# A change to a kernel

A Trainium2 kernel in raw Bass. Each change is traced through the code before it is run; then its result is given, and at the end why.

## The inputs

The reference program's inputs, by name, type and shape:

~~~text
L0_attn_x: float32 [2, 512, 256]
L0_attn_w_qkv: float32 [768, 256]
L0_attn_w_out: float32 [256, 256]
L0_ffn_Wg: float32 [16, 256]
L0_ffn_W1: float32 [16, 176, 256]
L0_ffn_W3: float32 [16, 176, 256]
L0_ffn_W2: float32 [16, 256, 176]
L0_ffn_Ws1: float32 [352, 256]
L0_ffn_Ws3: float32 [352, 256]
L0_ffn_Ws2: float32 [256, 352]
L0_c: float32 [2, 256]
L0_wmod: float32 [256, 1536]
L1_attn_Wq: float32 [256, 256]
L1_attn_bq: float32 [256]
L1_attn_Wk: float32 [16, 256]
L1_attn_bk: float32 [16]
L1_attn_Wv: float32 [16, 256]
L1_attn_bv: float32 [16]
L1_attn_Wo: float32 [256, 256]
L1_attn_bo: float32 [256]
L1_ffn_w12: float32 [8, 256, 256]
L1_ffn_w3: float32 [8, 256, 128]
L1_ffn_router_w: float32 [8, 256]
L1_ffn_expert_bias: float32 [8]
L1_ffn_sw1: float32 [1024, 256]
L1_ffn_sw2: float32 [1024, 256]
L1_ffn_sw3: float32 [256, 1024]
L1_c: float32 [2, 256]
L1_wmod: float32 [256, 1536]
~~~

## The kernel

This version passes the check below. Parts that the changes do not touch are left out, as marked.

~~~python
from contextlib import ExitStack
import numpy as np
import concourse.bass as bass
from concourse import mybir
F32 = mybir.dt.float32
F32R = mybir.dt.float32r
I32 = mybir.dt.int32
ACT = mybir.ActivationFunctionType
ALU = mybir.AluOpType
X = mybir.AxisListType.X
P = 128
B, S, D = 2, 512, 256
KC = D // P
NT = S // P
H, DH = 16, 16
# ... lines 16 to 28 stand in the diff
TILES = [-(-(EXPERTS[l] * INTER[l] + SHARED[l]) // P) for l in range(2)]
TW = 2 * D + D
SELK = 64
SELW = TW + P
ONES_ROW = 48
RSQRT_MAGIC = float(0x5F3759DF)
def build(nc, io, out):
    ctx = ExitStack()
    with ctx:
        def sb(name, shape, dt=F32):
            return ctx.enter_context(nc.sbuf_tensor(name, shape, dt))
# ... lines 40 to 54 stand in the diff
        ct = sb("ct", [P, 2, KC, B])
        sc = sb("sc", [P, 2, KC, B])
# ... lines 57 to 63 left out
        wqkv = [sb(f"wqkv_{n}", [P, KC, 3 * D], F32R) for n in ("hi", "lo")]
        wout = [[sb(f"wout{l}_{n}", [P, KC, D], F32R) for n in ("hi", "lo")] for l in range(2)]
        wq1 = [sb(f"wq1_{n}", [P, KC, D], F32R) for n in ("hi", "lo")]
# ... lines 67 to 80 left out
        hF = sb("hF", [P, KC, B, S])
# ... lines 82 to 100 stand in the diff
        ez = sb("ez", [P, NT, 16])
# ... lines 102 to 107 left out
        cparts = sb("cparts", [P, B, NT, SELK])
        cT = sb("cT", [SELK, B, S], F32R)
        fw = [sb(f"fw_raw{s}", [P, SELW]) for s in range(2)]
        fwR = [[sb(f"fw{s}_{n}", [P, TW], F32R) for n in ("hi", "lo")] for s in range(2)]
# ... lines 112 to 120 stand in the diff
        consts = sem("consts")
        split = sem("split")
        pool_order = sem("pool_order")
        dve_order = sem("dve_order")
        act_order = sem("act_order")
        sc_done = sem("sc_done")
        scb_done = sem("scb_done")
        mod_ps = sem("mod_ps")
        modT_taken = sem("modT_taken")
        gate_taken = sem("gate_taken")
        xn_ready = sem("xn_ready")
        xt_ready = sem("xt_ready")
        h_ready = sem("h_ready")
        hi_ready = sem("hi_ready")
        hl_ready = sem("hl_ready")
        proj = sem("proj")
        qhi = sem("qhi")
        qlo = sem("qlo")
# ... lines 139 to 145 stand in the diff
        oT_hi = sem("oT_hi")
        oT_lo = sem("oT_lo")
        y_ps = sem("y_ps")
        x_new = sem("x_new")
        lg_ps = sem("lg_ps")
        z_ready = sem("z_ready")
        ez_ready = sem("ez_ready")
        cp_ready = sem("cp_ready")
        cT_ps = sem("cT_ps")
        cT_ready = sem("cT_ready")
        out_written = sem("out_written")
# ... lines 157 to 170 stand in the diff
                sp.dma_start(dst, src).then_inc(loaded[name], 16)
            load("ct", ct[:, :, :, :], io["ct"])
            load("x0", x[:, 0, :, :], io["x"][0:S, :].rearrange("(t p) d -> p t d", p=P))
# ... lines 174 to 188 left out
            load("ebias", ebias[:, :], io["ebias"].partition_broadcast(P))
# ... lines 190 to 221 stand in the diff
                sp.dma_start(fw[s][:, :], io[f"ffn{l}"][bass.ds(i, 1), :, :].rearrange("a p n -> (a p) n"))\
                    .then_inc(ff[l][f"w{s}"], 16)
            def load_ffn_all(l):
# ... lines 225 to 229 left out
                if TILES[l] % 2:
# ... lines 231 to 267 stand in the diff
                sp.dma_start(out[b * S:(b + 1) * S, :].rearrange("(t p) d -> p t d", p=P), x[:, b, :, :])\
                    .then_inc(out_written, 16)
            sp.wait_ge(out_written, 16 * B)
        @block.gpsimd
        def _(pool):
            order = [0]
            def then(ins):
                order[0] += 1
                ins.then_inc(pool_order, 1)
                pool.wait_ge(pool_order, order[0])
# ... lines 278 to 299 stand in the diff
                if not (isinstance(p, int) and p == 0):
                    pool.wait_ge(f["w2"], 2 * (2 * p + s - 1))
                nc.gpsimd.tensor_tensor(fsel[s][:, :], fw[s][0:SELK, TW:SELW], zeroR[0:SELK, :].bitcast(F32), ALU.add)
                nc.gpsimd.tensor_copy(fwR[s][0][:, :], fw[s][:, 0:TW]).then_inc(f["hi_w"], 1)
# ... lines 304 to 317 left out
        def _(pe):
            def ge(s, value):
                if not (isinstance(value, int) and value <= 0):
                    pe.wait_ge(s, value)
# ... lines 322 to 330 left out
            for l in range(2):
                pe.wait_ge(loaded[f"wmod{l}"], 16)
                for j in range(8):
                    col = (0, 1, 3, 4)[j // 2] * D + (j % 2) * P
# ... lines 335 to 340 left out
                for g in range(2):
                    for b in range(B):
                        col = (2, 5)[g] * D
# ... lines 344 to 360 left out
            for b in range(B):
                pe.wait_ge(hl_ready, 2 * b + 2)
                pe.wait_ge(split, 1)
                for m in range(4):
                    if b == 0:
                        pe.wait_ge(gate_taken, 4)
                    else:
                        pe.wait_ge(qlo, m + 1)
                    product(PS[:, m, :], lambda a, c: wqkv[a][:, c, m * P:(m + 1) * P],
                            lambda a, c: hR[a][:, c, b, :], KC).then_inc(proj, 1)
                for t in range(NT):
                    ins = product(PS[:, 4 + 2 * b + t // 2, (t % 2) * D:(t % 2 + 1) * D],
                                  lambda a, c: hR[a][:, c, b, t * P:(t + 1) * P],
# ... lines 374 to 479 stand in the diff
                for b in range(B):
# ... lines 481 to 493 left out
            def router(l):
                E = EXPERTS[l]
# ... lines 496 to 509 left out
            def ffn(l):
# ... lines 511 to 534 left out
                def pair(p):
                    for s in range(2):
                        up(p, s, 0)
                        if s == 1:
                            down(p, 0, 1)
                        elif not (isinstance(p, int) and p == 0):
                            down(p - 1, 1, 1)
                        up(p, s, 1)
                        down(p, s, 0)
# ... lines 544 to 563 left out
            for b in range(B):
# ... lines 565 to 575 left out
                for t in range(NT):
                    for c in range(KC):
                        ins = nc.tensor.matmul(PS[:, 3, t * DH:(t + 1) * DH], hF[:, c, b, t * P:(t + 1) * P],
                                               wkv1[:, c, DH:2 * DH], start=c == 0, stop=c == KC - 1)
# ... lines 580 to 586 stand in the diff
            ffn(1)
        @block.scalar
        def _(act):
            def ge(s, value):
                if not (isinstance(value, int) and value <= 0):
                    act.wait_ge(s, value)
            act.wait_ge(loaded["ct"], 16)
            nc.scalar.activation(sc[:, :, :, :], ct[:, :, :, :], ACT.Silu).then_inc(sc_done, 1)
            for l in range(2):
                act.wait_ge(mod_ps, 2 * l + 2)
                for g in range(2):
                    nc.scalar.activation(gate[:, l, g, :, :].rearrange("p b d -> p (b d)"), PS[:, 2 * l + g, :],
                                         ACT.Copy, scale=2.0).then_inc(gate_taken, 1)
            def norm_high(n):
                for b in range(B):
                    for c in range(KC):
                        act.wait_ge(h_ready, 2 * (2 * n + b) + c + 1)
# ... lines 604 to 668 stand in the diff
                        act.wait_ge(y_ps, 4 * l + 2)
                    for c in range(KC):
                        act.wait_ge(oT_ps, 4 * l + 2 * b + c + 1)
                        nc.scalar.activation(oTR[0][:, c, :], PS[:, 2 * b + c, :], ACT.Copy).then_inc(oT_hi, 1)
            def combine(l):
                for b in range(B):
                    act.wait_ge(cT_ps, 2 * l + b + 1)
                    nc.scalar.activation(cT[:, b, :], PS[0:SELK, 2 * b + 1, :], ACT.Copy).then_inc(cT_ready, 1)
            def ffn(l):
# ... lines 678 to 686 left out
                def pair(p):
                    for s in range(2):
                        for b in range(B):
                            unit(p, s, b)
# ... lines 691 to 698 left out
            for b in range(B):
                act.wait_ge(z_ready, b + 1)
                nc.scalar.activation(ez[:, :, :], lg[:, :, :], ACT.Exp).then_inc(ez_ready, 1)
# ... lines 702 to 706 left out
            nc.scalar.activation(bqs[:, :], bq[:, :], ACT.Copy, scale=SCALE).then_inc(act_order, 1)
            act.wait_ge(act_order, 1)
# ... lines 709 to 715 stand in the diff
                        .then_inc(qF_ready, 1)
                act.wait_ge(proj, 6 * B + 4 * b + 3)
                nc.scalar.activation(qF[0:DH, 2, :], PS[0:DH, 2, :], ACT.Identity, bias=bk[:, :]).then_inc(qF_ready, 1)
                for m in range(3):
# ... lines 720 to 726 stand in the diff
                act.wait_ge(lg_ps, B + b + 1)
# ... lines 728 to 735 left out
        def _(dve):
            order = [0]
            def then(ins):
                order[0] += 1
                ins.then_inc(dve_order, 1)
                dve.wait_ge(dve_order, order[0])
            def ge(s, value):
                if not (isinstance(value, int) and value <= 0):
                    dve.wait_ge(s, value)
            tt, ts, stt = nc.vector.tensor_tensor, nc.vector.tensor_scalar, nc.vector.scalar_tensor_tensor
# ... lines 746 to 786 left out
            def modulation():
                dve.wait_ge(mod_ps, 3)
# ... lines 789 to 794 left out
            for b in range(B):
                for m in range(4):
                    dve.wait_ge(qhi, 4 * b + m + 1)
                    stt(qkR[1][:, m, :], PS[:, m, :], SCALE if m < 2 else 1.0, qkR[0][:, m, :].bitcast(F32),
                        ALU.mult, ALU.subtract).then_inc(qlo, 1)
            g = gate[:, :, :, :, :].rearrange("p l g b d -> p (l g b d)")
            dve.wait_ge(gate_taken, 4)
# ... lines 802 to 869 stand in the diff
                    dve.wait_ge(done, count(i))
# ... lines 871 to 898 left out
            def combine_parts(b, c, E):
                then(nc.vector.tensor_copy(cR[:, :, 0:E], c))
                hi = cR[:, :, 0:E].bitcast(F32)
                nc.vector.tensor_copy(cparts[:, b, :, 0:E], hi)
                tt(cparts[:, b, :, 16:16 + E], c, hi, ALU.subtract).then_inc(cp_ready, 1)
            def router0():
                E, G = EXPERTS[0], 4
# ... lines 906 to 928 left out
            def router1():
                E = EXPERTS[1]
# ... lines 931 to 942 left out
            def ffn(l):
                f = ff[l]
                def unit(p, s, b):
# ... lines 946 to 953 left out
                    tt(hidR[b][1], hid[b], hidR[b][0].bitcast(F32), ALU.subtract).then_inc(f["lo"], 1)
                def pair(p):
                    for s in range(2):
                        for b in range(B):
                            unit(p, s, b)
# ... lines 959 to 969 left out
            ffn(0)
# ... lines 971 to 977 stand in the diff
                    dve.wait_ge(qhi, 4 * B + 3 * b + m + 1)
                    tt(qkR[1][0:rows, m, :], qF[0:rows, m, :], qkR[0][0:rows, m, :].bitcast(F32), ALU.subtract)\
                        .then_inc(qlo, 1)
                dve.wait_ge(proj, 6 * B + 4 * b + 4)
                tt(V1[:, :, b, 0:DH], PS[:, 3, 0:NT * DH].rearrange("p (t d) -> p t d", d=DH),
                   bv[:, :].unsqueeze(1).to_broadcast([P, NT, DH]), ALU.add).then_inc(v1_taken, 1)
# ... lines 984 to 988 left out
def shape_tables():
    q = np.arange(P)[:, None]
    c = np.arange(KEYS0)[None, :]
    band = (c >= q) & (c <= q + WIN)
# ... lines 993 to 999 stand in the diff
    for l in range(2):
        s = np.zeros((TILES[l], P, P), np.float32)
        for row in range(EXPERTS[l] * INTER[l] + SHARED[l]):
# ... lines 1003 to 1047 left out
~~~

## The check

Each version is built for the chip and then run in the instruction-level simulator with its race detector on. The run must end, and the outputs must be finite and agree with the reference within bounds. A version can fail by a data race, a semaphore race, a deadlock, NaN or inf, wrong values, a read of memory that it has not written, or a refusal by the build. The simulator fills memory that was never written with NaN and refuses most reads of bytes that still belong to an earlier tile.

## Change 1, to the kernel above

~~~diff
--- before.py
+++ after.py
@@ -16,13 +16,23 @@
 UNITS = B * H
 WIN = 64
 KEYS0 = P + WIN
-NEG = -1.0e30
+NEG = -2.0 ** 100
 EPS = 1e-5
 SCALE = DH ** -0.5
 VW = DH + 1
+ROWS = 4 * DH
+ROWSM = ROWS + 2
+SLOTS = 4
+QUADS = UNITS // SLOTS
+BQ = QUADS // B
+QP = 2 * P
 WIDTH1 = [2 * P, 2 * P, 3 * P, 4 * P]
 BANK1 = [(0, 0), (0, 2 * P), (1, 0), (2, 0)]
-BLOCKS1 = [(qt, kb) for qt in range(NT) for kb in range(qt + 1)]
+ORDER1 = [[0, 1, 3, 2], [2, 0, 1, 3]]
+SPAN1 = sum((NT - kb) * P for kb in range(NT))
+START1 = [{kb: sum((NT - j) * P for j in order[:i]) for i, kb in enumerate(order)} for order in ORDER1]
+CUT1 = [4 * P, 6 * P]
+FIRST1 = [1, 2]
 EXPERTS = [16, 8]
 INTER = [176, 128]
 SHARED = [352, 1024]
@@ -40,15 +50,18 @@
         def sem(name):
             return ctx.enter_context(nc.semaphore(name))
         PS = ctx.enter_context(nc.psum_tensor("PS", [P, 8, 512], F32))
-        qk0_scr = nc.dram_tensor("qk0_scr", [UNITS, 2, DH, 2, S], F32, kind="Internal").ap()
-        q1_scr = nc.dram_tensor("q1_scr", [UNITS, 2, DH, S], F32, kind="Internal").ap()
+        qk0_scr = nc.dram_tensor("qk0_scr", [UNITS, ROWS, 2, S], F32, kind="Internal").ap()
+        q1_scr = nc.dram_tensor("q1_scr", [UNITS, ROWS, S], F32, kind="Internal").ap()
         k1_scr = nc.dram_tensor("k1_scr", [B, 2, DH, S], F32, kind="Internal").ap()
+        mx_scr = [nc.dram_tensor(f"mx{l}_scr", [UNITS, 2, S], F32, kind="Internal").ap() for l in range(2)]
         x = sb("x", [P, B, NT, D])
         ident = sb("ident", [P, P])
         identR = sb("identR", [P, P], F32R)
-        maskR = sb("maskR", [P, 2 * KEYS0 + 2 * P], F32R)
+        maskR = sb("maskR", [P, 3 * KEYS0 + 3 * P], F32R)
         mask0 = [maskR[:, KEYS0:2 * KEYS0], maskR[:, 0:KEYS0]]
-        mask1 = maskR[:, 2 * KEYS0:]
+        mask0T = maskR[:, 2 * KEYS0:3 * KEYS0]
+        mask1 = maskR[:, 3 * KEYS0:3 * KEYS0 + 2 * P]
+        mask1T = maskR[:, 3 * KEYS0 + 2 * P:]
         zeroR = sb("zeroR", [P, P], F32R)
         tri = sb("tri", [P, 16, 16])
         rowvalid = sb("rowvalid", [P, 1])
@@ -82,19 +95,17 @@
         hR = [sb(f"h_{n}", [P, KC, B, S], F32R) for n in ("hi", "lo")]
         qkR = [sb(f"qk_{n}", [P, 4, S], F32R) for n in ("hi", "lo")]
         qF = w_raw[:, :, :].rearrange("p k n -> p (k n)").rearrange("p (m t) -> p m t", t=S)
-        qk = [sb(f"qk_slot{s}", [64, 2 * S + WIN], F32R) for s in range(2)]
-        k1 = sb("k1", [64, B, S], F32R)
+        qk = [sb(f"qk_slot{s}", [ROWSM, 2 * S + WIN], F32R) for s in range(SLOTS)]
+        k1 = sb("k1", [ROWSM, B, S], F32R)
         V = sb("V", [P, NT, UNITS, VW])
         V1 = sb("V1", [P, NT, B, VW])
-        mx = [sb(f"mx{s}", [P, NT]) for s in range(2)]
-        sh = [sb(f"sh{s}", [P, NT, KEYS0]) for s in range(2)]
-        W1SUM = sum(WIDTH1)
-        OFF1 = [sum(WIDTH1[:i]) for i in range(NT)]
-        pr = [sb(f"pr{s}", [P, W1SUM]) for s in range(2)]
+        nmx = sb("nmx", [P, UNITS * NT])
+        mxT = [sb(f"mxT_{n}", [H * NT, B, P], F32R) for n in ("hi", "lo")]
+        pr = [sb(f"pr{s}", [P, SPAN1]) for s in range(2)]
         scb = pr[0][:, 0:2 * KC * B * P].rearrange("p (n q) -> p n q", q=P)
-        pT = [sb(f"pT{s}", [P, 10, P]) for s in range(2)]
         rden = [sb(f"rden{s}", [P, NT]) for s in range(2)]
         o_nat = sb("o_nat", [P, NT, UNITS, DH])
+        mask_raw = o_nat[:, :, :, :].rearrange("p t u d -> p (t u d)")[:, 0:3 * KEYS0 + 3 * P]
         oTR = [w[:, :, :].rearrange("p k n -> p (k n)")[:, 0:KC * S].rearrange("p (c t) -> p c t", t=S) for w in wqkv]
         ytmp = xn
         lg = sb("lg", [P, NT, 16])
@@ -112,9 +123,8 @@
         fsel = [sb(f"fsel{s}", [SELK, P], F32R) for s in range(2)]
         gact = [pr[b][:, 0:S] for b in range(B)]
         gu = [pr[b][:, S:2 * S] for b in range(B)]
-        hid = [sh[b][:, :, :].rearrange("p t k -> p (t k)")[:, 0:S] for b in range(B)]
+        hid = [o_nat[:, :, :, :].rearrange("p t u d -> p (t u d)")[:, b * S:(b + 1) * S] for b in range(B)]
         hidR = [[qkR[a][:, b, :] for a in range(2)] for b in range(B)]
-        mask_raw = fw[0][:, 0:2 * KEYS0 + 2 * P]
         in_names = ["ct", "wmod0", "wmod1", "x0", "x1", "wqkv", "ident", "mask", "tri", "rowvalid", "wout0", "wq1",
                     "wkv1", "wout1", "wg0", "wg1", "bq", "bk", "bv", "bo", "ebias"]
         loaded = {n: sem(f"ld_{n}") for n in in_names}
@@ -139,7 +149,9 @@
         v_taken = sem("v_taken")
         v1_taken = sem("v1_taken")
         qF_ready = sem("qF_ready")
-        scr_written = sem("scr_written")
+        scr0_written = [sem(f"scr0_written{m}") for m in range(4)]
+        scr1_written = sem("scr1_written")
+        pr_zero = sem("pr_zero")
         k1_loaded = sem("k1_loaded")
         o_all = sem("o_all")
         oT_ps = sem("oT_ps")
@@ -157,14 +169,12 @@
         at = []
         for l in range(2):
             at.append({n: sem(f"at{l}_{n}") for n in (
-                "qk0", "qk1", "s", "sh", "nb", "p", "pt", "pts", "ptd", "o", "rd", "od")})
+                "qk0", "qk1", "qk2", "qk3", "s", "mxd", "mt", "mhi", "mlo", "mw0", "mw1", "st", "p", "o", "rd", "od")})
         ff = []
         for l in range(2):
             ff.append({n: sem(f"ff{l}_{n}") for n in (
                 "w0", "w1", "hi_w", "split", "g", "u", "c", "silu", "gu", "hid", "hi", "lo", "w2")})
         block = ctx.enter_context(nc.Block())
-        def pairs(count):
-            return count // 2
         @block.sync
         def _(sp):
             def load(name, dst, src):
@@ -190,32 +200,64 @@
             for n, (name, w) in enumerate((("wout0", D), ("wq1", D), ("wout1", D))):
                 sp.wait_ge(split, n + 1)
                 load(name, w_raw[:, :, 0:w], io[name].rearrange("k p n -> p k n"))
+            PLACES = (((0, 3), (1, 2)), ((0, 2), (1, 3)))
             for b in range(B):
                 for m in range(4):
-                    heads = qk0_scr[b * H + 8 * (m % 2):b * H + 8 * (m % 2) + 8, :, :, m // 2, :]
-                    for p, done in ((0, qhi), (1, qlo)):
+                    u = b * H + 8 * (m % 2)
+                    for part, done in ((0, qhi), (1, qlo)):
                         sp.wait_ge(done, 4 * b + m + 1)
-                        sp.dma_start(heads[:, p, :, :], qkR[p][:, m, :].bitcast(F32)).then_inc(scr_written, 16)
-            def load_qk0(n, s):
-                if not (isinstance(n, int) and n == 0):
-                    sp.wait_ge(at[0]["s"], 2 * n + s - 1)
-                u = 2 * n + s
-                both = qk0_scr[bass.ds(u, 1), :, :, :, :].rearrange("u l r a t -> (u l r) a t")
-                lo = qk0_scr[bass.ds(u, 1), 1, :, 0, :].rearrange("u r t -> (u r) t")
-                hi = qk0_scr[bass.ds(u, 1), 0, :, 0, :].rearrange("u r t -> (u r) t")
-                arrived = at[0][f"qk{s}"]
-                q, k = qk[s][:, 0:S].bitcast(F32), qk[s][:, S + WIN:].bitcast(F32)
-                sp.dma_start(q[0:32, :], both[:, 0, :]).then_inc(arrived, 16)
-                sp.dma_start(q[32:48, :], lo).then_inc(arrived, 16)
-                sp.dma_start(q[48:64, :], hi).then_inc(arrived, 16)
-                sp.dma_start(k[0:32, :], both[:, 1, :]).then_inc(arrived, 16)
-                sp.dma_start(k[32:64, :], both[:, 1, :]).then_inc(arrived, 16)
-            sp.wait_ge(scr_written, 16 * 8 * B)
-            for s in range(2):
-                load_qk0(0, s)
-            with sp.Fori(1, UNITS // 2) as n:
-                for s in range(2):
-                    load_qk0(n, s)
+                        for row in PLACES[m // 2][part]:
+                            sp.dma_start(qk0_scr[u:u + 8, row * DH:(row + 1) * DH, m // 2, :],
+                                         qkR[part][:, m, :].bitcast(F32)).then_inc(scr0_written[m], 16)
+            def load_scores(l, g, s):
+                per = (1, 3)[l]
+                if not (isinstance(g, int) and g == 0):
+                    sp.wait_ge(at[l]["s"], per * (4 * g + s - 3))
+                load_rows(l, 4 * g + s, s)
+            def load_rows(l, u, s):
+                if l == 0:
+                    dst = qk[s][0:ROWS, :].bitcast(F32)
+                    src = qk0_scr[bass.ds(u, 1), :, :, :].rearrange("u r a t -> (u r) a t")
+                    both = bass.AP(dst.tensor, dst.offset, [dst.ap[0], [S + WIN, 2], [1, S]])
+                    sp.dma_start(both, src).then_inc(at[l][f"qk{s}"], 16)
+                else:
+                    sp.dma_start(qk[s][0:ROWS, 0:S].bitcast(F32),
+                                 q1_scr[bass.ds(u, 1), :, :].rearrange("u r t -> (u r) t")).then_inc(at[l][f"qk{s}"], 16)
+            def load_keys_major(l, g, s):
+                per = (1, 2)[l]
+                if isinstance(g, int) and g == 0:
+                    sp.wait_ge(at[l]["s"], (1, 3)[l] * (UNITS - 3 + s))
+                else:
+                    sp.wait_ge(at[l]["st"], per * (4 * g + s - 3))
+                u = 4 * g + s
+                load_rows(l, u, s)
+                sp.dma_start(qk[s][ROWS:ROWSM, 0:S].bitcast(F32),
+                             mx_scr[l][bass.ds(u, 1), :, :].rearrange("u r t -> (u r) t")).then_inc(at[l][f"qk{s}"], 16)
+            def load_attention(l):
+                for s in range(SLOTS):
+                    load_scores(l, 0, s)
+                with sp.Fori(1, BQ) as g:
+                    for s in range(SLOTS):
+                        load_scores(l, g, s)
+                if l == 0:
+                    for m in range(4):
+                        sp.wait_ge(scr0_written[m], 16 * 4 * B)
+                with sp.Fori(BQ, QUADS) as g:
+                    for s in range(SLOTS):
+                        load_scores(l, g, s)
+                sp.wait_ge(at[l]["mw0"], 16 * 2)
+                for s in range(SLOTS):
+                    load_keys_major(l, 0, s)
+                with sp.Fori(1, BQ) as g:
+                    for s in range(SLOTS):
+                        load_keys_major(l, g, s)
+                sp.wait_ge(at[l]["mw1"], 16 * 2)
+                with sp.Fori(BQ, QUADS) as g:
+                    for s in range(SLOTS):
+                        load_keys_major(l, g, s)
+            for m in range(4):
+                sp.wait_ge(scr0_written[m], 16 * 4)
+            load_attention(0)
             def load_ffn(l, p, s, i):
                 if not (isinstance(p, int) and p == 0):
                     sp.wait_ge(ff[l]["split"], 2 * p + s - 1)
@@ -231,37 +273,21 @@
                     load_ffn(l, TILES[l] // 2, 0, TILES[l] - 1)
             load_ffn_all(0)
             for b in range(B):
-                for p, done in ((0, qhi), (1, qlo)):
+                for part, done in ((0, qhi), (1, qlo)):
                     sp.wait_ge(done, 4 * B + 3 * b + 3)
                     for c in range(KC):
-                        sp.dma_start(q1_scr[b * H + 8 * c:b * H + 8 * c + 8, p, :, :],
-                                     qkR[p][:, c, :].bitcast(F32))\
-                            .then_inc(scr_written, 16)
-                    sp.dma_start(k1_scr[b, p, :, :], qkR[p][0:DH, 2, :].bitcast(F32)).then_inc(scr_written, 16)
-            sp.wait_ge(scr_written, 16 * (8 * B + 6 * B))
+                        u = b * H + 8 * c
+                        for row in PLACES[0][part]:
+                            sp.dma_start(q1_scr[u:u + 8, row * DH:(row + 1) * DH, :], qkR[part][:, c, :].bitcast(F32))\
+                                .then_inc(scr1_written, 16)
+                    sp.dma_start(k1_scr[b, part, :, :], qkR[part][0:DH, 2, :].bitcast(F32)).then_inc(scr1_written, 16)
+            sp.wait_ge(scr1_written, 16 * 10 * B)
             for b in range(B):
                 for r in range(2):
                     sp.dma_start(k1[32 * r:32 * r + 32, b, :].bitcast(F32),
                                  k1_scr[b, :, :, :].rearrange("l r t -> (l r) t")).then_inc(k1_loaded, 16)
-            def load_q1(n, s):
-                if not (isinstance(n, int) and n == 0):
-                    sp.wait_ge(at[1]["s"], 3 * (2 * n + s - 1))
-                else:
-                    sp.wait_ge(at[0]["s"], UNITS)
-                u = 2 * n + s
-                arrived = at[1][f"qk{s}"]
-                q = qk[s][:, 0:S].bitcast(F32)
-                sp.dma_start(q[0:32, :], q1_scr[bass.ds(u, 1), :, :, :].rearrange("u l r t -> (u l r) t"))\
-                    .then_inc(arrived, 16)
-                sp.dma_start(q[32:48, :], q1_scr[bass.ds(u, 1), 1, :, :].rearrange("u r t -> (u r) t"))\
-                    .then_inc(arrived, 16)
-                sp.dma_start(q[48:64, :], q1_scr[bass.ds(u, 1), 0, :, :].rearrange("u r t -> (u r) t"))\
-                    .then_inc(arrived, 16)
-            for s in range(2):
-                load_q1(0, s)
-            with sp.Fori(1, UNITS // 2) as n:
-                for s in range(2):
-                    load_q1(n, s)
+            sp.wait_ge(at[0]["st"], UNITS)
+            load_attention(1)
             load_ffn_all(1)
             for b in range(B):
                 sp.wait_ge(x_new, 3 * B + b + 1)
@@ -278,22 +304,29 @@
             nc.gpsimd.memset(cparts[:, :, :, :], 0.0).then_inc(consts, 1)
             nc.gpsimd.memset(V[:, :, :, :], 1.0).then_inc(consts, 1)
             nc.gpsimd.memset(V1[:, :, :, :], 1.0).then_inc(consts, 1)
-            for s in range(2):
-                nc.gpsimd.memset(pT[s][:, :, :], 0.0).then_inc(consts, 1)
+            for s in range(SLOTS):
                 nc.gpsimd.memset(qk[s][:, :].bitcast(F32), 0.0).then_inc(consts, 1)
             nc.gpsimd.memset(zeroR[:, :].bitcast(F32), 0.0).then_inc(consts, 1)
+            pool.wait_ge(consts, 8)
+            nc.gpsimd.memset(cparts[:, :, :, ONES_ROW:ONES_ROW + 1], 1.0).then_inc(consts, 1)
             pool.wait_ge(loaded["ident"], 16)
             nc.gpsimd.tensor_copy(identR[:, :], ident[:, :]).then_inc(consts, 1)
             pool.wait_ge(loaded["mask"], 16)
             nc.gpsimd.tensor_copy(maskR[:, :], mask_raw).then_inc(consts, 1)
-            pool.wait_ge(consts, 10)
-            nc.gpsimd.memset(cparts[:, :, :, ONES_ROW:ONES_ROW + 1], 1.0).then_inc(consts, 1)
+            for i, rows in enumerate([k1[ROWS:ROWSM, :, :]] + [qk[s][ROWS:ROWSM, S + WIN:] for s in range(SLOTS)]):
+                pool.wait_ge(consts, 11 + i)
+                nc.gpsimd.memset(rows.bitcast(F32), 1.0).then_inc(consts, 1)
+            pool.wait_ge(consts, 16)
             for name, pair, w in (("wqkv", wqkv, 3 * D), ("wout0", wout[0], D), ("wq1", wq1, D),
                                   ("wout1", wout[1], D)):
                 pool.wait_ge(loaded[name], 16)
                 then(nc.gpsimd.tensor_copy(pair[0][:, :, :], w_raw[:, :, 0:w]))
                 nc.gpsimd.tensor_tensor(pair[1][:, :, :], w_raw[:, :, 0:w], pair[0][:, :, :].bitcast(F32),
                                         ALU.subtract).then_inc(split, 1)
+            pool.wait_ge(mod_ps, 4)
+            for s in range(2):
+                nc.gpsimd.memset(pr[s][:, 0:NT * QP].rearrange("p (t k) -> p t k", k=QP)[:, :, KEYS0:], 0.0)\
+                    .then_inc(pr_zero, 1)
             def split_tile(l, p, s):
                 f = ff[l]
                 pool.wait_ge(f[f"w{s}"], 16 * (p + 1))
@@ -374,106 +407,113 @@
                                   lambda a, c: wqkv[a][:, c, 2 * D:3 * D], KC)
                     if t % 2:
                         ins.then_inc(proj, 1)
-            def scores0(n, s):
-                a = at[0]
-                ge(a[f"qk{s}"], 16 * 5 * (n + 1))
-                ge(a["sh"], 2 * n + s - 1)
-                for t in range(NT):
-                    dst = PS[:, 2 * s + t // 2, (t % 2) * KEYS0:(t % 2 + 1) * KEYS0]
-                    nc.tensor.matmul(dst, identR[:, :], mask0[t == 0], start=True, stop=False)
-                    ins = nc.tensor.matmul(dst, qk[s][:, t * P:(t + 1) * P],
-                                           qk[s][:, S + t * P:S + t * P + KEYS0], start=False, stop=True)
-                ins.then_inc(a["s"], 1)
-            def transposes0(n, s):
-                a = at[0]
-                u = 2 * n + s
-                ge(a["p"], u + 1)
-                ge(a["pts"], u)
-                for t in range(NT):
-                    p = pr[s][:, t * KEYS0:(t + 1) * KEYS0]
-                    if t:
-                        nc.tensor.transpose(PS[0:WIN, 5, t * P:(t + 1) * P], p[:, 0:WIN], ident[:, :])
-                    ins = nc.tensor.transpose(PS[:, 4, t * P:(t + 1) * P], p[:, WIN:], ident[:, :])
-                ins.then_inc(a["pt"], 1)
-            def values0(n, s):
-                a = at[0]
-                u = 2 * n + s
-                ge(a["pts"], u + 1)
+            def scores(l, g, s, b):
+                a = at[l]
+                u = 4 * g + s
+                ge(a[f"qk{s}"], 16 * (g + 1))
+                if l == 0:
+                    ge(a["mxd"], u - 1)
+                    for t in range(NT):
+                        dst = PS[:, 2 * (s % 2) + t // 2, (t % 2) * KEYS0:(t % 2 + 1) * KEYS0]
+                        nc.tensor.matmul(dst, qk[s][0:ROWS, t * P:(t + 1) * P],
+                                         qk[s][0:ROWS, S + t * P:S + t * P + KEYS0], start=True, stop=False)
+                        ins = nc.tensor.matmul(dst, identR[:, :], mask0[t == 0], start=False, stop=True)
+                    ins.then_inc(a["s"], 1)
+                    return
+                ge(a["mxd"], 3 * (u - 1))
+                for qt in range(NT):
+                    bank, col = BANK1[qt]
+                    bank += 3 * (s % 2)
+                    diagonal = WIDTH1[qt] - qt * P
+                    nc.tensor.matmul(PS[:, bank, col:col + WIDTH1[qt]], qk[s][0:ROWS, qt * P:(qt + 1) * P],
+                                     k1[0:ROWS, b, 0:WIDTH1[qt]], start=True, stop=True)
+                    ins = nc.tensor.matmul(PS[:, bank, col + qt * P:col + WIDTH1[qt]], identR[:, :],
+                                           mask1[:, 0:diagonal], start=False, stop=True, skip_group_check=True)
+                    if qt:
+                        ins.then_inc(a["s"], 1)
+            def max_rows(l, b):
+                a = at[l]
+                pe.wait_ge(a["mxd"], (1, 3)[l] * H * (b + 1))
+                if b:
+                    pe.wait_ge(a["mlo"], 1)
+                nc.tensor.transpose(PS[0:H * NT, 6, 0:P], nmx[:, b * H * NT:(b + 1) * H * NT], ident[:, :])\
+                    .then_inc(a["mt"], 1)
+            def keys_major(l, g, s, b):
+                a = at[l]
+                u = 4 * g + s
+                ge(a[f"qk{s}"], 16 * QUADS + 32 * (g + 1))
+                if l == 0:
+                    ge(a["p"], u - 1)
+                    for kb in range(NT):
+                        dst = PS[:, 2 * (s % 2) + kb // 2, (kb % 2) * KEYS0:(kb % 2 + 1) * KEYS0]
+                        nc.tensor.matmul(dst, qk[s][:, S + WIN + kb * P:S + WIN + (kb + 1) * P],
+                                         qk[s][:, kb * P:kb * P + KEYS0], start=True, stop=False)
+                        ins = nc.tensor.matmul(dst, identR[:, :], mask0T, start=False, stop=True)
+                    ins.then_inc(a["st"], 1)
+                    return
+                h = s % 2
+                for i, kb in enumerate(ORDER1[h]):
+                    if i in (0, FIRST1[h]):
+                        ge(a["p"], 2 * (u - 2) + (1 if i == 0 else 2))
+                    col = h * SPAN1 + START1[h][kb]
+                    n = (NT - kb) * P
+                    bank, col = col // S, col % S
+                    nc.tensor.matmul(PS[:, bank, col:col + n], k1[:, b, kb * P:(kb + 1) * P], qk[s][:, kb * P:S],
+                                     start=True, stop=True)
+                    ins = nc.tensor.matmul(PS[:, bank, col:col + P], identR[:, :], mask1T, start=False, stop=True,
+                                           skip_group_check=True)
+                    if i in (FIRST1[h] - 1, NT - 1):
+                        ins.then_inc(a["st"], 1)
+            def values(l, g, s, b):
+                a = at[l]
+                u = 4 * g + s
+                h = s % 2
+                ge(a["p"], (l + 1) * (u + 1))
                 ge(a["od"], u - 1)
                 for t in range(NT):
-                    dst = PS[:, 6 + s, t * VW:(t + 1) * VW]
-                    ins = nc.tensor.matmul(dst, pT[s][:, t, :], V[:, t, bass.ds(u, 1), :].rearrange("p a w -> p (a w)"),
-                                           start=True, stop=t == 0)
-                    if t:
-                        ins = nc.tensor.matmul(dst, pT[s][:, NT + t, :],
-                                               V[:, t - 1, bass.ds(u, 1), :].rearrange("p a w -> p (a w)"),
-                                               start=False, stop=True)
+                    dst = PS[:, 6 + h, t * VW:(t + 1) * VW]
+                    if l == 0:
+                        blocks = [(t, t * QP)] + [(t - 1, (t - 1) * QP + P)] * (t > 0)
+                    else:
+                        blocks = [(kb, START1[h][kb] + (t - kb) * P) for kb in range(t + 1)]
+                    for i, (kb, col) in enumerate(blocks):
+                        v = V1[:, kb, b, :] if l else V[:, kb, bass.ds(u, 1), :].rearrange("p a w -> p (a w)")
+                        ins = nc.tensor.matmul(dst, pr[h][:, col:col + P], v, start=i == 0, stop=i == len(blocks) - 1)
                 ins.then_inc(a["o"], 1)
-            def scores1(n, s):
-                a = at[1]
-                u = 2 * n + s
-                b = n // (H // 2)
-                ge(a[f"qk{s}"], 16 * 3 * (n + 1))
-                for qt in range(NT):
-                    bank, col = BANK1[qt]
-                    if qt != 1:
-                        ge(a["p"], 4 * (u - 1) + (2, 0, 3, 4)[qt])
-                    dst = PS[:, bank, col:col + WIDTH1[qt]]
-                    diagonal = WIDTH1[qt] - qt * P
-                    nc.tensor.matmul(PS[:, bank, col + qt * P:col + WIDTH1[qt]], identR[:, :],
-                                     mask1[:, 0:diagonal], start=True, stop=True)
-                    ins = nc.tensor.matmul(dst, qk[s][:, qt * P:(qt + 1) * P],
-                                           k1[:, bass.ds(b, 1), 0:WIDTH1[qt]].rearrange("p a w -> p (a w)"),
-                                           start=False, stop=True, skip_group_check=True)
-                    if qt:
-                        ins.then_inc(a["s"], 1)
-            def transposes1(n, s):
-                a = at[1]
-                u = 2 * n + s
-                ge(a["p"], 4 * u + 4)
-                for i, (qt, kb) in enumerate(BLOCKS1):
-                    if i == 0:
-                        ge(a["pts"], u)
-                    if i == 4:
-                        ge(a["ptd"], u)
-                    ins = nc.tensor.transpose(PS[:, 3 + i // 4, (i % 4) * P:(i % 4 + 1) * P],
-                                              pr[s][:, OFF1[qt] + kb * P:OFF1[qt] + (kb + 1) * P], ident[:, :])
-                    if i in (3, 9):
-                        ins.then_inc(a["pt"], 1)
-            def values1(n, s):
-                a = at[1]
-                u = 2 * n + s
-                b = n // (H // 2)
-                ge(a["pts"], u + 1)
-                ge(a["ptd"], u + 1)
-                ge(a["od"], u - 1)
-                for i, (qt, kb) in enumerate(BLOCKS1):
-                    ins = nc.tensor.matmul(PS[:, 6 + s, qt * VW:(qt + 1) * VW], pT[s][:, i, :],
-                                           V1[:, kb, bass.ds(b, 1), :].rearrange("p a w -> p (a w)"),
-                                           start=kb == 0, stop=kb == qt)
-                ins.then_inc(a["o"], 1)
-            def attention(scores, transposes, values):
-                last = UNITS // 2 - 1
-                def pair(n):
-                    scores(n, 1)
-                    transposes(n, 0)
-                    if not (isinstance(n, int) and n == 0):
-                        values(n - 1, 1)
-                    if not (isinstance(n, int) and n == last):
-                        scores(n + 1, 0)
-                    transposes(n, 1)
-                    values(n, 0)
-                scores(0, 0)
-                pair(0)
-                pair(1)
-                with pe.Fori(2, last) as n:
-                    pair(n)
-                pair(last)
-                values(last, 1)
+            def attention(l):
+                def first(g, b):
+                    for s in range(SLOTS):
+                        scores(l, g, s, b)
+                def second(g, b):
+                    for s in range(SLOTS):
+                        if s < SLOTS - 1:
+                            keys_major(l, g, s + 1, b)
+                        elif isinstance(g, int) and g == BQ - 1:
+                            keys_major(l, g + 1, 0, 1)
+                        elif not (isinstance(g, int) and g == QUADS - 1):
+                            keys_major(l, g + 1, 0, b)
+                        values(l, g, s, b)
+                first(0, 0)
+                with pe.Fori(1, BQ) as g:
+                    first(g, 0)
+                first(BQ, 1)
+                max_rows(l, 0)
+                with pe.Fori(BQ + 1, QUADS) as g:
+                    first(g, 1)
+                max_rows(l, 1)
+                keys_major(l, 0, 0, 0)
+                pe.wait_ge(at[l]["mlo"], B)
+                second(0, 0)
+                with pe.Fori(1, BQ - 1) as g:
+                    second(g, 0)
+                second(BQ - 1, 0)
+                with pe.Fori(BQ, QUADS - 1) as g:
+                    second(g, 1)
+                second(QUADS - 1, 1)
             pe.wait_ge(qlo, 4 * B)
             pe.wait_ge(v_taken, 2 * B)
-            pe.wait_ge(consts, 11)
-            attention(scores0, transposes0, values0)
+            pe.wait_ge(consts, 16)
+            attention(0)
             def out_projection(l):
                 pe.wait_ge(at[l]["od"], UNITS)
                 pe.wait_ge(split, (2, 4)[l])
@@ -580,7 +620,7 @@
                 ins.then_inc(proj, 1)
             pe.wait_ge(k1_loaded, 16 * 2 * B)
             pe.wait_ge(v1_taken, B)
-            attention(scores1, transposes1, values1)
+            attention(1)
             out_projection(1)
             norm_transposes(3)
             router(1)
@@ -604,65 +644,55 @@
                         nc.scalar.activation(hR[0][:, c, b, :], hF[:, c, b, :], ACT.Copy).then_inc(hi_ready, 1)
             norm_high(0)
             for b in range(B):
-                if b:
-                    act.wait_ge(scr_written, 16 * 8)
                 for m in range(4):
                     act.wait_ge(proj, 6 * b + m + 1)
+                    if b:
+                        act.wait_ge(scr0_written[m], 16 * 4)
                     nc.scalar.activation(qkR[0][:, m, :], PS[:, m, :], ACT.Copy, scale=SCALE if m < 2 else 1.0)\
                         .then_inc(qhi, 1)
                 for i in range(2):
                     act.wait_ge(proj, 6 * b + 4 + i + 1)
-                    act.wait_ge(consts, 11)
+                    act.wait_ge(consts, 16)
                     for j in range(2):
                         ins = nc.scalar.activation(
                             V[:, 2 * i + j, b * H:(b + 1) * H, 0:DH],
                             PS[:, 4 + 2 * b + i, j * D:(j + 1) * D].rearrange("p (h d) -> p h d", d=DH), ACT.Copy)
                     ins.then_inc(v_taken, 1)
-            def exp0(n, s):
-                a = at[0]
-                u = 2 * n + s
-                ge(a["sh"], u + 1)
-                ge(a["pt"], u - 1)
-                nc.scalar.activation(pr[s][:, 0:NT * KEYS0], sh[s][:, :, :].rearrange("p t k -> p (t k)"), ACT.Exp)\
-                    .then_inc(a["p"], 1)
-            def evacuate0(n, s):
-                a = at[0]
-                u = 2 * n + s
-                ge(a["pt"], u + 1)
+            def max_high(l, b):
+                a = at[l]
+                act.wait_ge(a["mt"], b + 1)
+                nc.scalar.activation(mxT[0][:, b, :], PS[0:H * NT, 6, 0:P], ACT.Copy).then_inc(a["mhi"], 1)
+                for part, done in ((0, "mhi"), (1, "mlo")):
+                    act.wait_ge(a[done], b + 1)
+                    act.dma_start(mx_scr[l][b * H:(b + 1) * H, part, :].rearrange("u (t q) -> u t q", q=P),
+                                  mxT[part][:, b, :].bitcast(F32)).then_inc(a[f"mw{b}"], 16)
+            def exponentials(l, g, s):
+                a = at[l]
+                u = 4 * g + s
+                h = s % 2
                 ge(a["o"], u - 1)
-                nc.scalar.activation(pT[s][:, 0:NT, :].rearrange("p t q -> p (t q)"), PS[:, 4, :], ACT.Copy)
-                nc.scalar.activation(pT[s][WIN:P, NT + 1:2 * NT, :].rearrange("p t q -> p (t q)"), PS[0:WIN, 5, P:],
-                                     ACT.Copy).then_inc(a["pts"], 1)
-            def exp1(n, s):
-                a = at[1]
-                u = 2 * n + s
-                ge(a["pt"], 2 * (u - 1))
-                for qt in range(NT):
-                    bank, col = BANK1[qt]
-                    if qt != 1:
-                        ge(a["nb"], 3 * u + bank + 1)
-                    nc.scalar.activation(pr[s][:, OFF1[qt]:OFF1[qt] + WIDTH1[qt]], PS[:, bank, col:col + WIDTH1[qt]],
-                                         ACT.Exp, bias=mx[s][:, qt:qt + 1]).then_inc(a["p"], 1)
-            def evacuate1(n, s):
-                a = at[1]
-                u = 2 * n + s
-                ge(a["pt"], 2 * u + 1)
-                ge(a["o"], u - 1)
-                nc.scalar.activation(pT[s][:, 0:4, :].rearrange("p t q -> p (t q)"), PS[:, 3, :], ACT.Copy)\
-                    .then_inc(a["pts"], 1)
-            def attention(exp, evacuate):
-                def pair(n):
-                    exp(n, 0)
-                    if not (isinstance(n, int) and n == 0):
-                        evacuate(n - 1, 1)
-                    exp(n, 1)
-                    evacuate(n, 0)
-                pair(0)
-                pair(1)
-                with act.Fori(2, UNITS // 2) as n:
-                    pair(n)
-                evacuate(UNITS // 2 - 1, 1)
-            attention(exp0, evacuate0)
+                if l == 0:
+                    ge(a["st"], u + 1)
+                    nc.scalar.activation(
+                        pr[h][:, 0:NT * QP].rearrange("p (a t k) -> p a t k", t=2, k=QP)[:, :, :, 0:KEYS0],
+                        PS[:, 2 * h:2 * h + 2, 0:2 * KEYS0].rearrange("p a (t k) -> p a t k", k=KEYS0), ACT.Exp)\
+                        .then_inc(a["p"], 1)
+                    return
+                flat = PS[:, 0:5, :].rearrange("p a q -> p (a q)")[:, h * SPAN1:(h + 1) * SPAN1]
+                for i, (lo, hi) in enumerate(((0, CUT1[h]), (CUT1[h], SPAN1))):
+                    ge(a["st"], 2 * u + i + 1)
+                    nc.scalar.activation(pr[h][:, lo:hi], flat[:, lo:hi], ACT.Exp).then_inc(a["p"], 1)
+            def attention(l):
+                def quad(g):
+                    for s in range(SLOTS):
+                        exponentials(l, g, s)
+                for b in range(B):
+                    max_high(l, b)
+                quad(0)
+                with act.Fori(1, QUADS) as g:
+                    quad(g)
+            act.wait_ge(pr_zero, 2)
+            attention(0)
             def out_high(l):
                 for b in range(B):
                     if b:
@@ -709,7 +739,7 @@
             for b in range(B):
                 if b:
                     act.wait_ge(qlo, 4 * B + 3)
-                    act.wait_ge(scr_written, 16 * (8 * B + 6))
+                    act.wait_ge(scr1_written, 16 * 10)
                 for m in range(KC):
                     act.wait_ge(proj, 6 * B + 4 * b + m + 1)
                     nc.scalar.activation(qF[:, m, :], PS[:, m, :], ACT.Identity, bias=bqs[:, m:m + 1], scale=SCALE)\
@@ -720,7 +750,7 @@
                     rows = P if m < 2 else DH
                     act.wait_ge(qF_ready, 3 * b + m + 1)
                     nc.scalar.activation(qkR[0][0:rows, m, :], qF[0:rows, m, :], ACT.Copy).then_inc(qhi, 1)
-            attention(exp1, evacuate1)
+            attention(1)
             out_high(1)
             norm_high(3)
             for b in range(B):
@@ -802,68 +832,58 @@
             ts(gsign, g, 0.0, 0.5, ALU.is_ge, ALU.subtract)
             then(stt(gabs, g, -1.0, g, ALU.mult, ALU.max))
             then(stt(g, gabs, 0.5, gsign, ALU.max, ALU.mult))
-            def maxima0(n, s):
-                a = at[0]
-                u = 2 * n + s
-                ge(a["s"], u + 1)
-                scores = PS[:, 2 * s:2 * s + 2, 0:2 * KEYS0].rearrange("p a (t k) -> p a t k", k=KEYS0)
-                top = mx[s][:, :].rearrange("p (a t) -> p a t", t=2)
-                nc.vector.tensor_reduce(top, scores, X, ALU.max).then_inc(a["nb"], 1)
-                ge(a["nb"], u + 1)
-                ge(a["p"], u - 1)
-                tt(sh[s][:, :, :].rearrange("p (a t) k -> p a t k", t=2), scores,
-                   top.unsqueeze(3).to_broadcast([P, 2, 2, KEYS0]), ALU.subtract).then_inc(a["sh"], 1)
-            def maxima1(n, s):
-                a = at[1]
-                u = 2 * n + s
-                ge(a["p"], 4 * (u - 1))
+            def maxima(l, g, s):
+                a = at[l]
+                u = 4 * g + s
+                h = s % 2
+                if l == 0:
+                    ge(a["s"], u + 1)
+                    nc.vector.tensor_reduce(
+                        nmx[:, bass.ds(NT * u, NT)].rearrange("p (a t) -> p a t", t=2),
+                        PS[:, 2 * h:2 * h + 2, 0:2 * KEYS0].rearrange("p a (t k) -> p a t k", k=KEYS0), X, ALU.max,
+                        negate=True).then_inc(a["mxd"], 1)
+                    return
                 for bank, qt, k, w in ((0, 0, 2, 2 * P), (1, 2, 1, 3 * P), (2, 3, 1, 4 * P)):
                     ge(a["s"], 3 * u + bank + 1)
-                    nc.vector.tensor_reduce(mx[s][:, qt:qt + k], PS[:, bank, 0:k * w].rearrange("p (t k) -> p t k", k=w),
-                                            X, ALU.max, negate=True).then_inc(a["nb"], 1)
-            def evacuate1(n, s):
-                a = at[1]
-                u = 2 * n + s
-                ge(a["pt"], 2 * u + 2)
-                ge(a["o"], u - 1)
-                nc.vector.tensor_copy(pT[s][:, 4:10, :].rearrange("p t q -> p (t q)"),
-                                      PS[:, 4:6, :].rearrange("p a q -> p (a q)")[:, 0:6 * P]).then_inc(a["ptd"], 1)
-            def normalise(l, n, s):
+                    nc.vector.tensor_reduce(nmx[:, bass.ds(NT * u + qt, k)],
+                                            PS[:, 3 * h + bank, 0:k * w].rearrange("p (t k) -> p t k", k=w),
+                                            X, ALU.max, negate=True).then_inc(a["mxd"], 1)
+            def max_low(l, b):
                 a = at[l]
-                u = 2 * n + s
+                dve.wait_ge(a["mhi"], b + 1)
+                tt(mxT[1][:, b, :], PS[0:H * NT, 6, 0:P], mxT[0][:, b, :].bitcast(F32), ALU.subtract)\
+                    .then_inc(a["mlo"], 1)
+            def normalise(l, g, s):
+                a = at[l]
+                u = 4 * g + s
+                h = s % 2
                 ge(a["o"], u + 1)
-                o = PS[:, 6 + s, 0:NT * VW].rearrange("p (t w) -> p t w", w=VW)
-                nc.vector.reciprocal(rden[s][:, :], o[:, :, DH]).then_inc(a["rd"], 1)
+                o = PS[:, 6 + h, 0:NT * VW].rearrange("p (t w) -> p t w", w=VW)
+                nc.vector.reciprocal(rden[h][:, :], o[:, :, DH]).then_inc(a["rd"], 1)
                 ge(a["rd"], (l + 1) * u + 1)
                 if l:
-                    tt(rden[s][:, 0:1], rden[s][:, 0:1], rowvalid[:, :], ALU.mult).then_inc(a["rd"], 1)
+                    tt(rden[h][:, 0:1], rden[h][:, 0:1], rowvalid[:, :], ALU.mult).then_inc(a["rd"], 1)
                     ge(a["rd"], 2 * u + 2)
                 tt(o_nat[:, :, bass.ds(u, 1), :].rearrange("p t u d -> p t (u d)"), o[:, :, 0:DH],
-                   rden[s][:, :].unsqueeze(2).to_broadcast([P, NT, DH]), ALU.mult).then_inc(a["od"], 1)
+                   rden[h][:, :].unsqueeze(2).to_broadcast([P, NT, DH]), ALU.mult).then_inc(a["od"], 1)
             def attention(l):
-                def step(n, s):
-                    if l == 0:
-                        maxima0(n, s)
-                    else:
-                        maxima1(n, s)
-                        if s:
-                            evacuate1(n, 0)
-                        elif not (isinstance(n, int) and n == 0):
-                            evacuate1(n - 1, 1)
-                    if not (isinstance(n, int) and n == 0):
-                        normalise(l, n - 1, s)
-                def pair(n):
-                    step(n, 0)
-                    step(n, 1)
-                pair(0)
-                pair(1)
-                with dve.Fori(2, UNITS // 2) as n:
-                    pair(n)
-                last = UNITS // 2 - 1
-                if l:
-                    evacuate1(last, 1)
-                normalise(l, last, 0)
-                normalise(l, last, 1)
+                def first(g):
+                    for s in range(SLOTS):
+                        maxima(l, g, s)
+                def second(g):
+                    for s in range(SLOTS):
+                        normalise(l, g, s)
+                first(0)
+                with dve.Fori(1, BQ) as g:
+                    first(g)
+                first(BQ)
+                max_low(l, 0)
+                with dve.Fori(BQ + 1, QUADS) as g:
+                    first(g)
+                max_low(l, 1)
+                second(0)
+                with dve.Fori(1, QUADS) as g:
+                    second(g)
             attention(0)
             def gated(b, l, which, banks, done, count):
                 for i in range(2):
@@ -971,7 +991,7 @@
             norm(2)
             dve.wait_ge(loaded["bv"], 16)
             dve.wait_ge(loaded["rowvalid"], 16)
-            dve.wait_ge(consts, 11)
+            dve.wait_ge(consts, 16)
             for b in range(B):
                 for m in range(3):
                     rows = P if m < 2 else DH
@@ -993,7 +1013,8 @@
     later = np.where(band, 0.0, NEG)
     first = np.where(band & (c >= WIN), 0.0, NEG)
     causal = np.where(np.arange(P)[None, :] < q, 0.0, NEG)
-    mask = np.concatenate([first, later, causal, np.full((P, P), NEG)], 1).astype(np.float32)
+    bandT = np.where((c >= q) & (c <= q + WIN), 0.0, NEG)
+    mask = np.concatenate([first, later, bandT, causal, np.full((P, P), NEG), causal.T], 1).astype(np.float32)
     tri = np.broadcast_to(np.tril(np.ones((16, 16)), -1), (P, 16, 16)).astype(np.float32)
     rowvalid = (q > 0).astype(np.float32)
     sel = []
~~~

### Trace

1. Hunks in order.
 - Constants: `NEG = -2.0 ** 100`, ROWS 64, ROWSM 66, SLOTS 4, QUADS 8, BQ 4, QP 256, and ORDER1/START1/CUT1/FIRST1 for layer 1 keys-major blocks.
 - DRAM: qk0_scr and q1_scr hold 64 rows per unit; mx_scr is new. maskR is 960 wide.
 - SBUF: four qk slots of 66 rows; nmx and mxT added; sh, pT and mx removed; pr is 1280 wide; hid and mask_raw move into o_nat.
 - Semaphores: scr0_written[4], scr1_written, pr_zero, and new per-layer names.
 - SP: scatter by PLACES, two load passes. Pool: consts becomes 16, plus pr_zero memsets.
 - PE: scores, max_rows (bank 6), keys_major (banks 0-4), values (banks 6, 7).
 - ACT: max_high with its DMAs, exponentials. DVE: maxima, max_low, normalise. Tables: bandT and causal.T.

2. Space. Removed per partition: sh 6144, pT 10240, pr 1024, mx 32, total 17440 bytes. Added: qk 8704, nmx 512, mxT 2048, maskR 1280, total 12544. SBUF use shrinks. Listed semaphores come to about 120, below the 256 on the core, of which some are reserved.

3. Does `consts` reach 16 without gaps? cparts, V, V1, four qk and zeroR give 8; ones row 9; identR 10; maskR 11; the five row memsets wait 11..15 and end at 16. SP's `sp.wait_ge(split, n + 1)` follows pool's wait of 16, so the slot memsets precede every slot DMA.

4. Operand pairing. PLACES puts q hi in rows 0,3 and lo in 1,2; k hi in 0,2 and lo in 1,3. Products are hi·hi, lo·lo, qlo·khi, qhi·klo. k1 is hi, lo, hi, lo, which matches. The pair-load AP reaches column 0 and column 576 = S+WIN. How its dtype follows `dst.tensor` after the bitcast is not shown.

5. Can `scr0_written[m]` be met by the wrong DMAs? Four DMAs per b give 64. ACT waits 64 before writing m for b=1, so b=1 DMAs are issued only after b=0 has landed. SP waits 128 before g=4. For layer 1, each b issues 2·(4+1)=10 DMAs and the waits are 160 and 320. These agree.

6. Slot reuse. First pass, slot s at g waits `s` ≥ 4g+s-3, the previous occupant's count; layer 1 multiplies by 3. PE waits 16(g+1). Second pass starts at `s` ≥ 29+s, and PE waits 128+32(g+1) for two DMAs. g=1, s=0 waits st ≥ 1 (2 in layer 1); g=7, s=3 waits 28 (56). Rows 64-65 hold the maxima in the query columns, ones in the key columns and zeros in the pad.

7. Could the max exchange deadlock? PE finishes quad 4, with u=19 needing mxd 18, then max_rows(0) needs mxd 16. ACT makes mhi 1, DVE leaves quad 4 and makes mlo 1, ACT issues two DMAs into mw0. PE's u=22 needs mxd 21, which DVE gives after max_low(0). max_rows(1) waits mxd 32 and mlo 1, so bank 6 is free. The chain moves, and mw0 and mw1 each need the full 32.

8. Masks and numbers. bandT permits k ≤ c ≤ k+64, the transposed window. Layer 1 query 0 has maximum -2^100; its negation is exact in the high part. Keys-major gives score+2^100 = 2^100, then the mask gives 0 and exp 1; rowvalid clears that row. No inf arises.

9. Layer 0 keys-major. Unit u writes banks 2h, 2h+1 after `p` ≥ u-1, so exp of u-2 is done. In a bank each group is finished with its mask before the next `start`. pr columns 192:256 of each block are zeroed after mod_ps 4, and ACT waits pr_zero 2. No bank is shared between the two parities.

10. Layer 1 keys-major places, with `bank, col = col // S, col % S`.
 - h=0: kb0 at 0 (bank 0), kb1 at 512 and kb3 at 896 (bank 1), kb2 at 1024, which is bank 2 columns 0:256.
 - h=1: kb2 at 1280, which is bank 2 columns 256:512; kb0 at 1536 (bank 3); kb1 at 2048 and kb3 at 2432 (bank 4).
 Bytes are disjoint, but bank 2 belongs to both parities.

11. Is ACT's read of bank 2 for unit u-1 ordered against PE's write for unit u? ACT's h=0 second part reads flat 512:1280, banks 1 and 2, and yields p = 2(u-1)+2. PE for u (h=1) at i=0 writes bank 2 after `ge(a["p"], 2 * (u - 2) + (1 if i == 0 else 2))`. For u=1 that is -1, skipped. PE goes from keys_major(0) straight into keys_major(1), since `keys_major(l, g, s + 1, b)` precedes `values(l, g, s, b)`. Needed: p ≥ 2.

12. Middle trip, u=9: the wait is p ≥ 15, while unit 8's bank 2 read ends at p=18. The preceding values(7) waits only p ≥ 16. Opposite parity, u=10: kb2 writes bank 2 after p ≥ 18, while unit 9's first exp reads flat 1280:2048, banks 2 and 3, and ends at p=19. The preceding values(8) needs p ≥ 18. Last, u=31: the wait is 59 and values(29) gives 60, against 62 needed. `o` and `od` hold nothing more: exponentials waits on `o`, and PE waits on `od` only up to u-1, after the keys_major in question.

13. Does a disjoint column range excuse it? The Trainium skill's PSUM page says TensorE writing while ScalarE reads the same bank and quadrant collides, disjoint columns included, raises PSUM_COLLISION and mostly returns wrong data. All 128 partitions are used on both sides. The replaced code waited for a whole bank before PE rewrote it.

14. Remaining places. values waits p (l+1)(u+1) and od u-1; exp waits o u-1 before reusing pr[h]; normalise uses banks 6+h with rd counts of 1 or 2 per unit. mask_raw in o_nat is read before consts 16, long before normalise writes. hid in o_nat follows the transposes of o_nat, whose lines are partly left out.

15. Weighing. Build limits, counts and arithmetic held where printed. The fault is bank 2 shared by consecutive layer 1 units, with no wait between ACT's read and PE's write, in both parities. What remains uncertain is whether the detector works by bank or by bytes. The forecast is a race report of a PSUM bank conflict in the second pass of layer 1.

Verdict before the run: it fails with a data race (chance of passing: 35 in 100).

### Result

The version failed with a data race.

~~~text
PsumBankConflict: PSUM bank conflict (core 0): Activation READ(PS) and the earlier PE WRITE(PS) both use PSUM bank 2, partitions 0-31, and nothing orders them: the earlier instruction is PE instruction #2584 and engine Activation is only synchronized with PE instructions through #2582.
Prior Instruction I-2640 :  PE Matmult out=[dt.float32@PS_set+1280:[[4096, 128], [1, 128]]] in=[dt.float32r@maskR_set+832:[[960, 128], [1, 128]], dt.float32r@identR_set:[[128, 128], [1, 128]]] start_tensor_calc=False stop_tensor_calc=True tile_size=(128, 128) tile_position=(0, 0) 
Current Instruction I-3855 : ACT Activation wait:S[at1_st]>=2 out=[dt.float32@pr0_set+512:[[1280, 128], [1, 768]]] in=[dt.float32@PS_set+512:[[4096, 128], [1, 768]], 0, 1, 0] func=ActivationFunctionType.Exp  update:S[at1_p]++1
~~~

## Why change 1 failed

Another version passed the same check. Against the failing version (the hunks that bear on the fault; one other is left out):

~~~diff
--- before.py
+++ after.py
@@ -28,11 +28,9 @@
 QP = 2 * P
 WIDTH1 = [2 * P, 2 * P, 3 * P, 4 * P]
 BANK1 = [(0, 0), (0, 2 * P), (1, 0), (2, 0)]
-ORDER1 = [[0, 1, 3, 2], [2, 0, 1, 3]]
+ORDER1 = [0, 1, 3, 2]
 SPAN1 = sum((NT - kb) * P for kb in range(NT))
-START1 = [{kb: sum((NT - j) * P for j in order[:i]) for i, kb in enumerate(order)} for order in ORDER1]
-CUT1 = [4 * P, 6 * P]
-FIRST1 = [1, 2]
+START1 = {kb: sum((NT - j) * P for j in ORDER1[:i]) for i, kb in enumerate(ORDER1)}
 EXPERTS = [16, 8]
 INTER = [176, 128]
 SHARED = [352, 1024]
@@ -451,18 +449,16 @@
                         ins = nc.tensor.matmul(dst, identR[:, :], mask0T, start=False, stop=True)
                     ins.then_inc(a["st"], 1)
                     return
-                h = s % 2
-                for i, kb in enumerate(ORDER1[h]):
-                    if i in (0, FIRST1[h]):
-                        ge(a["p"], 2 * (u - 2) + (1 if i == 0 else 2))
-                    col = h * SPAN1 + START1[h][kb]
+                for i, kb in enumerate(ORDER1):
+                    if i < 2:
+                        ge(a["p"], 2 * (u - 2) + i + 1)
                     n = (NT - kb) * P
-                    bank, col = col // S, col % S
+                    bank, col = 3 * (s % 2) + START1[kb] // S, START1[kb] % S
                     nc.tensor.matmul(PS[:, bank, col:col + n], k1[:, b, kb * P:(kb + 1) * P], qk[s][:, kb * P:S],
                                      start=True, stop=True)
                     ins = nc.tensor.matmul(PS[:, bank, col:col + P], identR[:, :], mask1T, start=False, stop=True,
                                            skip_group_check=True)
-                    if i in (FIRST1[h] - 1, NT - 1):
+                    if i in (0, NT - 1):
                         ins.then_inc(a["st"], 1)
             def values(l, g, s, b):
                 a = at[l]
@@ -678,8 +674,8 @@
                         PS[:, 2 * h:2 * h + 2, 0:2 * KEYS0].rearrange("p a (t k) -> p a t k", k=KEYS0), ACT.Exp)\
                         .then_inc(a["p"], 1)
                     return
-                flat = PS[:, 0:5, :].rearrange("p a q -> p (a q)")[:, h * SPAN1:(h + 1) * SPAN1]
-                for i, (lo, hi) in enumerate(((0, CUT1[h]), (CUT1[h], SPAN1))):
+                flat = PS[:, 3 * h:3 * h + 3, :].rearrange("p a q -> p (a q)")
+                for i, (lo, hi) in enumerate(((0, S), (S, SPAN1))):
                     ge(a["st"], 2 * u + i + 1)
                     nc.scalar.activation(pr[h][:, lo:hi], flat[:, lo:hi], ACT.Exp).then_inc(a["p"], 1)
             def attention(l):
~~~

In layer 1, `flat` packs both parities into banks 0-4. With `col = h * SPAN1 + START1[h][kb]` and SPAN1 = 1280, unit 0's kb2 takes bank 2 columns 0:256 and unit 1's kb2 takes columns 256:512.

After the matmuls of unit 0, PE waits for `mlo` and starts unit 1. Its guard at i=0 is 2(1-2)+1 = -1, so it is skipped. The write at `PS_set+1280` (I-2640, PE #2584) therefore waits for none of ACT's exponentials; `mlo` and the slot's DMAs depend only on ACT's earlier work in `max_high`. ACT's second exponential of unit 0 waits `S[at1_st]>=2`, which covers PE through #2582, and reads PS 512:1280, that is banks 1 and 2. Nothing orders the two.

The rule comes from the message and from the PSUM skill page: a pair is judged by bank and 32-partition quadrant, so disjoint columns do not help.

The repair cures it. One order for both parities and `bank = 3 * (s % 2) + START1[kb] // S` give banks 0-2 and 3-5, and the reader's `PS[:, 3 * h:3 * h + 3, :]` matches. The waits at i=0 and i=1 then cover the exponentials of unit u-2 on the same banks.

A chip would be harmed where the accesses overlap in time: the page reports PSUM_COLLISION and mostly wrong data for a TensorE write against a ScalarE read. Not run on a chip.

The trace in hindsight. The real cause was reached. Step 11 decided it: `ge(a["p"], 2 * (u - 2) + (1 if i == 0 else 2))` gives -1 for u=1, while p ≥ 2 was needed. Step 10's column map and step 12's counts recount correctly (u=9: 15 against 18; u=10: 18 against 19; u=31: 59, then 60 from values, against 62). 

Step 15's doubt, bank or bytes, is settled by the message: disjoint columns of bank 2 are refused. Step 4 leaves open how the AP's dtype follows the bitcast; the passing version keeps that line, so it is accepted there. Step 14 leans on left-out lines for `hid`. The reverse-parity collision named in step 12 is not in the message; the repair's bank split removes it too.

To carry over. When score blocks are packed across PSUM banks for two alternating units, map each block to its bank for both parities, and check that every bank one unit writes while the other is being read is guarded by the reader's completion, even where the columns are disjoint.
